# A change to a kernel

A Trainium2 kernel in raw Bass for eight cores. Each change is traced through the code before it is run; then its result is given, and at the end why.

## The inputs

From the reference program:

~~~python
kernel_name = 'mk_seq_postln_d1_jaxref_1024_255f34'
def setup_inputs(seed: int = 0):
    np.random.seed(seed)
    _w = jnp.asarray
    def _L0_attn_setup():
        import jax, jax.numpy as jnp
        import numpy as np
        D_MODEL = 1024
        N_HEADS = 16
        D_HEAD = D_MODEL // N_HEADS
        BLOCK = 128
        B, T = (2, 2048)
        def _flash_attention(Q, K, V, block_size, scale):
            Bb, H, Tt, d = Q.shape
            n_blocks = Tt // block_size
            Kb = K.reshape(Bb, H, n_blocks, block_size, d).transpose(2, 0, 1, 3, 4)
            Vb = V.reshape(Bb, H, n_blocks, block_size, d).transpose(2, 0, 1, 3, 4)
            starts = jnp.arange(n_blocks) * block_size
            q_pos = jnp.arange(Tt)
            def step(carry, xs):
                m, l, acc = carry
                kb, vb, st = xs
                scores = scale * jnp.einsum('bhtd,bhsd->bhts', Q, kb)
                kv_pos = st + jnp.arange(block_size)
                future = kv_pos[None, :] > q_pos[:, None]
                scores = jnp.where(future[None, None], -jnp.inf, scores)
                m_new = jnp.maximum(m, jnp.max(scores, axis=-1, keepdims=True))
                p = jnp.exp(scores - m_new)
                corr = jnp.exp(m - m_new)
                l = corr * l + jnp.sum(p, axis=-1, keepdims=True)
                acc = corr * acc + jnp.einsum('bhts,bhsd->bhtd', p, vb)
                return ((m_new, l, acc), None)
            m0 = jnp.full((Bb, H, Tt, 1), -jnp.inf, dtype=jnp.float32)
            l0 = jnp.zeros((Bb, H, Tt, 1), dtype=jnp.float32)
            a0 = jnp.zeros((Bb, H, Tt, d), dtype=jnp.float32)
            (m, l, acc), _ = jax.lax.scan(step, (m0, l0, a0), (Kb, Vb, starts))
            return acc / jnp.maximum(l, 1e-12)
        key = jax.random.key(seed)
        ks = jax.random.split(key, 5)
        x = jax.random.normal(ks[0], (B, T, D_MODEL), dtype=jnp.float32)
        def init_w(k):
            return jax.random.normal(k, (D_MODEL, D_MODEL), dtype=jnp.float32) / np.sqrt(D_MODEL).astype(np.float32)
        return {'x': x, 'Wq': init_w(ks[1]), 'Wk': init_w(ks[2]), 'Wv': init_w(ks[3]), 'Wo': init_w(ks[4])}
    _L0_attn_in = _L0_attn_setup()
    def _L0_ffn_setup():
        import jax, jax.numpy as jnp
        import numpy as np
        DIM = 1024
        HIDDEN = 3072
        SCALE = 1.0 / 127.0
        def _dequant(w_int, dtype):
            return w_int.astype(dtype) * jnp.asarray(SCALE, dtype)
        key = jax.random.key(seed)
        k_x, k_g, k_u, k_d = jax.random.split(key, 4)
        x = jax.random.normal(k_x, (4, 2048, DIM), dtype=jnp.float32)
        w_gate = jax.random.randint(k_g, (HIDDEN, DIM), -127, 128, dtype=jnp.int32)
        w_up = jax.random.randint(k_u, (HIDDEN, DIM), -127, 128, dtype=jnp.int32)
        w_down = jax.random.randint(k_d, (DIM, HIDDEN), -127, 128, dtype=jnp.int32)
        return {'x': x, 'w_gate': w_gate, 'w_up': w_up, 'w_down': w_down}
    _L0_ffn_in = _L0_ffn_setup()
    _d = {
        "L0_attn_x": _L0_attn_in["x"],
        "L0_attn_Wq": _L0_attn_in["Wq"],
        "L0_attn_Wk": _L0_attn_in["Wk"],
        "L0_attn_Wv": _L0_attn_in["Wv"],
        "L0_attn_Wo": _L0_attn_in["Wo"],
        "L0_ffn_w_gate": _L0_ffn_in["w_gate"],
        "L0_ffn_w_up": _L0_ffn_in["w_up"],
        "L0_ffn_w_down": _L0_ffn_in["w_down"],
    }
    _x0 = _d["L0_attn_x"]
    _d["L0_attn_x"] = jax.random.normal(jax.random.fold_in(jax.random.key(seed), 1), (4, 4096, 1024), dtype=_x0.dtype)
    del _x0
    return _d
~~~

## The kernel

This version passes the check below. Parts that the changes do not touch are left out, as marked.

~~~python
import numpy as np
import ml_dtypes
from contextlib import ExitStack
import concourse.bass as bass
import concourse.mybir as mybir
from concourse.bass_utils import run_bass_kernel_spmd
F32 = mybir.dt.float32
BF16 = mybir.dt.bfloat16
I32 = mybir.dt.int32
AF = mybir.ActivationFunctionType
AX = mybir.AxisListType
ALU = mybir.AluOpType
SBUF_BASE = 16512
FULL_CFG = dict(D=1024, NH=16, DH=64, HID=3072, T=4096, B=4,
                SCALE=0.125, QSCALE=1.0 / 127.0, EPS=1e-5)
# ... lines 16 to 33 left out
    def inc(self, instr, k=1):
        instr.then_inc(self.h, k)
        self.n += k
        return self.n
def wait(engine, sem, value):
    if value > 0:
        engine.wait_ge(sem.h, value)
def bank_steps(g):
    steps = []
    for kb in range(8 * g):
# ... lines 44 to 47 left out
    for base, m in ((own, 0), (oth, 1)):
        steps.append(([(base + 1, 128, 384, 0), (base + 3, 384, 128, 384)], (m, 384)))
    steps.append(([(own + 2, 256, 256, 0), (oth + 2, 256, 256, 256)], (2, 256)))
    return steps
def build_program(cfg):
    D, NH, HID, T = cfg["D"], cfg["NH"], cfg["HID"], cfg["T"]
    NCH = D // 128
    NHC = HID // 128
    TOWN = T // 2
    NTS = T // 512
    NBANK = TOWN // 512
    NPASS = NH // 2
    NTT = TOWN // 128
# ... lines 61 to 63 left out
    QS = cfg["QSCALE"]
    VW = 4 * 65
    EPS = float(cfg["EPS"])
    nc = bass.Bass("TRN2", target_bir_lowering=False, num_devices=1)
    pe, dve, act, pool, sp_q = nc.tensor, nc.vector, nc.scalar, nc.gpsimd, nc.sync
    xP = nc.dram_tensor("xP", [NTS, 128, NCH * 512], F32, kind="ExternalInput").ap()
    xtok = nc.dram_tensor("xtok", [TOWN, D], F32, kind="ExternalInput").ap()
    wqP = nc.dram_tensor("wqP", [NPASS, 128, NCH * 128], F32, kind="ExternalInput").ap()
    wkP = nc.dram_tensor("wkP", [NPASS, 128, NCH * 128], F32, kind="ExternalInput").ap()
    wvP = nc.dram_tensor("wvP", [NPASS // 2, 128, NCH * 256], F32, kind="ExternalInput").ap()
    woP = nc.dram_tensor("woP", [128, NCH * D], F32, kind="ExternalInput").ap()
    wguP = nc.dram_tensor("wguP", [NHC, 128, 2 * D], I32, kind="ExternalInput").ap()
    wdP = nc.dram_tensor("wdP", [128, NHC * D], I32, kind="ExternalInput").ap()
# ... lines 77 to 79 left out
    yout = nc.dram_tensor("yout", [TOWN, D], F32, kind="ExternalOutput").ap()
    linvd = nc.dram_tensor("linvd", [NPASS * NBANK, 1024], F32, kind="Internal").ap()
    wgub = nc.dram_tensor("wgub", [NHC, 128, 2 * D], BF16, kind="Internal").ap()
    wdb = nc.dram_tensor("wdb", [128, NHC * D], BF16, kind="Internal").ap()
    KB = 1024
    st = ExitStack()
    with st:
# ... lines 87 to 100 left out
        xb = [at_a(f"xb{i}", [128, NCH * 512], BF16) for i in range(NTS)]
        at_a = region(A0)
        x1 = [at_a(f"x1_{t}", [128, D], F32) for t in range(NTT)]
        at_b = region(B0)
        ofm = at_b("ofm", [128, NCH * TOWN], BF16)
        wkq = [at_b(f"wkq{i}", [128, NCH * 128], BF16) for i in range(4)]
        wkb, wqb = [wkq[2], wkq[0]], [wkq[3], wkq[1]]
        wvb = [at_b(f"wvb{i}", [128, NCH * 256], BF16) for i in range(2)]
        at_b = region(B0 + 32 * KB)
        wob = at_b("wob", [128, NCH * D], BF16)
        at_b = region(B0)
        wd = at_b("wd", [128, NHC * D], BF16)
        at_c = region(C0)
        kbuf = [at_c(f"kbuf{i}", [128, T], BF16) for i in range(2)]
        qbuf = [at_c(f"qbuf{i}", [128, TOWN], BF16) for i in range(2)]
        vbuf = [at_c(f"vbuf{i}", [128, 32 * VW], BF16) for i in range(2)]
        at_c = region(C0)
        ybf = [at_c(f"ybf{i}", [128, D], BF16) for i in range(3)]
# ... lines 119 to 124 left out
        wgu = [at_c(f"wgu{i}", [128, 2 * D], BF16) for i in range(NWB)]
# ... lines 126 to 147 left out
        s_pe = Sem(st, nc, "s_pe")
        s_dve = Sem(st, nc, "s_dve")
        s_act = Sem(st, nc, "s_act")
        s_ini = Sem(st, nc, "s_ini")
        s_xb = [Sem(st, nc, f"s_xb{i}") for i in range(NTS)]
        s_wk = [Sem(st, nc, f"s_wk{i}") for i in range(2)]
        s_wq = [Sem(st, nc, f"s_wq{i}") for i in range(2)]
        s_wv = [Sem(st, nc, f"s_wv{i}") for i in range(2)]
# ... lines 156 to 158 left out
        s_wo = Sem(st, nc, "s_wo")
        s_x1 = [Sem(st, nc, f"s_x1{i}") for i in range(4)]
# ... lines 161 to 170 left out
        for i in range(2):
            ones_at = vbuf[i][:, :].rearrange("p (k c) -> p k c", c=65)[:, :, 64:65]
# ... lines 173 to 175 left out
        wk_at, wq_at, wv_at = {}, {}, {}
        def load_wk(p):
            wk_at[p] = s_wk[p % 2].inc(pool.dma_start(wkb[p % 2][:, :], wkP[p]), 16)
        def load_wq(p):
            wq_at[p] = s_wq[p % 2].inc(pool.dma_start(wqb[p % 2][:, :], wqP[p]), 16)
        def load_wv(v):
            wv_at[v] = s_wv[v % 2].inc(pool.dma_start(wvb[v % 2][:, :], wvP[v]), 16)
        def load_x(ts):
            s_xb[ts].inc(pool.dma_start(xb[ts][:, :], xP[ts]), 16)
# ... lines 185 to 187 left out
        load_wv(0)
        for ts in range(1, NTS):
            load_x(ts)
        load_wk(1)
        load_wq(1)
        load_wv(1)
        att_ps = ExitStack()
        sps = [att_ps.enter_context(nc.psum_tensor(f"sps{i}", [128, 1024], F32))
               for i in range(2)]
        ops = att_ps.enter_context(nc.psum_tensor("ops", [65, 1024], F32))
        pp = [att_ps.enter_context(nc.psum_tensor(f"pp{i}", [128, 512], F32))
              for i in range(2)]
# ... lines 200 to 210 stand in the diff
            wait(pe, s_wk[p % 2], wk_at[p])
            wait(pe, s_xb[ts], 16)
            for c in range(NCH):
                mm = pe.matmul(pp[i][:, :], wkb[p % 2][:, c * 128:(c + 1) * 128],
                               xb[ts][:, c * 512:(c + 1) * 512],
                               start=(c == 0), stop=(c == NCH - 1))
                if c < NCH - 1:
                    yield 1.0
            s_pe.inc(mm)
            wait(dve, s_pe, s_pe.n)
            s_dve.inc(dve.tensor_copy(kbuf[p % 2][:, ts * 512:(ts + 1) * 512], pp[i][:, :]))
            pp_free[i] = s_dve.n
            k_ready[p] = s_dve.n
            yield 1.0
        def q_group(p, g):
            i = next_pp()
            wait(pe, s_dve, pp_free[i])
            wait(pe, s_wq[p % 2], wq_at[p])
            wait(pe, s_xb[2 * g], 16)
            for c in range(NCH):
                mm = pe.matmul(pp[i][:, :], wqb[p % 2][:, c * 128:(c + 1) * 128],
                               xb[2 * g][:, c * 512:(c + 1) * 512],
                               start=(c == 0), stop=(c == NCH - 1))
                if c < NCH - 1:
                    yield 1.0
            s_pe.inc(mm)
            wait(dve, s_pe, s_pe.n)
            s_dve.inc(dve.tensor_scalar_mul(qbuf[p % 2][:, g * 512:(g + 1) * 512],
                                            pp[i][:, :], cfg["SCALE"]))
            pp_free[i] = s_dve.n
            q_ready[p] = s_dve.n
            yield 1.0
        def v_group(v, ts, half):
            i = next_pp()
            wait(pe, s_dve, pp_free[i])
            wait(pe, s_wv[v % 2], wv_at[v])
            wait(pe, s_xb[ts], 16)
            for b in range(2):
                t0 = (2 * half + b) * 128
                for c in range(NCH):
                    mm = pe.matmul(pp[i][:, b * 256:(b + 1) * 256],
                                   xb[ts][:, c * 512 + t0:c * 512 + t0 + 128],
                                   wvb[v % 2][:, c * 256:(c + 1) * 256],
                                   start=(c == 0), stop=(c == NCH - 1))
                    if b == 0 or c < NCH - 1:
                        yield 0.52
            s_pe.inc(mm)
            wait(dve, s_pe, s_pe.n)
            kb = ts * 4 + half * 2
            dst = vbuf[v % 2][:, kb * VW:(kb + 2) * VW].rearrange(
                "p (k c) -> p k c", c=65)[:, :, 0:64]
            src = pp[i][:, :].rearrange("p (k c) -> p k c", c=64)
            s_dve.inc(dve.tensor_copy(dst, src))
# ... lines 264 to 337 stand in the diff
        act_c = [0]
        e8_free = [0]
        def squares(p, part):
            src = (kbuf[p % 2][:, 0:2048], kbuf[p % 2][:, 2048:4096], qbuf[p % 2][:, :])[part]
            wait(dve, s_dve, max(k_ready[p], q_ready.get(p, 0)))
            wait(dve, s_pe, sq_free[0])
            for h in range(2):
                s_dve.inc(dve.tensor_mul(sq[:, h * 1024:(h + 1) * 1024],
                                         src[:, h * 1024:(h + 1) * 1024],
                                         src[:, h * 1024:(h + 1) * 1024]))
            sq_at[0] = s_dve.n
        def norms(p, part):
            i = next_pp()
            wait(pe, s_dve, max(pp_free[i], sq_at[0], preset))
            for j in range(4):
                mm = pe.matmul(pp[i][32 * j:32 * j + 32, :], onesb[:, :],
                               sq[:, j * 512:(j + 1) * 512], start=True, stop=True)
            s_pe.inc(mm)
            sq_free[0] = s_pe.n
            wait(dve, s_pe, s_pe.n)
            s_dve.inc(dve.reduce_max(red[:, part:part + 1], pp[i][:, :], axis=AX.X))
            pp_free[i] = s_dve.n
            nrm_at[part] = s_dve.n
# ... lines 361 to 369 left out
        def gather_max(p):
            i = next_pp()
            wait(pe, s_dve, max(pp_free[i], sq_at[1]))
            e8_free[0] = s_pe.inc(pe.matmul(pp[i][:, 0:8], onesf[:, :], e8[:, :],
# ... lines 374 to 376 left out
            s_dve.inc(dve.reduce_max(kq[:, 0:2], pp[i][:, 0:8].rearrange(
                "p (a b) -> p a b", a=2), axis=AX.X))
            pp_free[i] = s_dve.n
            sq_at[1] = s_dve.n
        def roots(p):
# ... lines 382 to 386 left out
            c_ready[p] = s_dve.inc(dve.scalar_tensor_tensor(
                cbias[p % 2][:, 0:1], kq[:, 0:1], -1.0, kq[:, 1:2],
                op0=ALU.mult, op1=ALU.mult))
        pending = []
        tick = [0]
        pieces = [(wgub[n], wguP[n]) for n in range(NHC)]
        pieces += [(wdb[:, n * 2 * D:(n + 1) * 2 * D], wdP[:, n * 2 * D:(n + 1) * 2 * D])
                   for n in range(NHC // 2)]
        def convert_piece():
            if pieces:
                to, of = pieces.pop(0)
                wait(pool, s_pe, s_pe.n)
                s_cv.inc(pool.dma_start(to, of), 16)
        def wo_load(n):
            s_wo.inc(pool.dma_start(wob[:, n * D:(n + 1) * D], woP[:, n * D:(n + 1) * D]), 16)
        def x1_load(t, x_done):
            wait(pool, s_pe, x_done)
            s_x1[t // 4].inc(pool.dma_start(x1[t][:, :], xtok[t * 128:(t + 1) * 128, :]), 16)
        def x_done(tiles):
            for k, t in enumerate(range(2 * tiles[0], 2 * tiles[-1] + 2)):
                pending.append((tick[0] + 1 + 3 * k, lambda t=t, n=s_pe.n: x1_load(t, n)))
# ... lines 408 to 457 stand in the diff
            if ts % 2 == 0:
                for _ in q_group(0, ts // 2):
                    pass
            if ts < NTS - 1:
                for h in range(2):
                    for _ in v_group(0, ts, h):
                        pass
            if ts == NTS // 2:
                squares(0, 0)
            if ts == NTS // 2 + 1:
                norms(0, 0)
# ... lines 469 to 479 stand in the diff
        norms(0, 1)
        squares(0, 2)
        for _ in v_group(0, NTS - 1, 1):
# ... lines 483 to 489 stand in the diff
        for p in range(NPASS):
            for g in range(NBANK):
                bs = bank_steps(g)
                for n, (segs, mask) in enumerate(bs):
                    plan.append(dict(p=p, g=g, unit=p * NBANK + g, segs=segs, mask=mask,
                                     first=(n == 0), last=(n == len(bs) - 1),
                                     opens=(g == 0 and n == 0)))
        exp_at = {}
        pt_at = {}
        pv_at = {}
        evac_at = [0]
        wo_ready = {}
        def scores(j):
            s = plan[j]
            p, g = s["p"], s["g"]
            buf = sps[j % 2]
            kt, qt = kbuf[p % 2], qbuf[p % 2]
            if j >= 2:
                wait(pe, s_act, exp_at[j - 2])
            if s["opens"]:
                wait(pe, s_dve, max(k_ready[p], q_ready[p]))
            for kb, q0, w, so in s["segs"]:
                for h in range(2):
                    r = slice(64 * h, 64 * h + 64)
                    mm = pe.matmul(buf[:, h * 512 + so:h * 512 + so + w],
                                   kt[r, kb * 128:kb * 128 + 128],
                                   qt[r, g * 512 + q0:g * 512 + q0 + w],
                                   start=True, stop=True)
            s_pe.inc(mm)
            wait(act, s_pe, s_pe.n)
            if s["opens"]:
                wait(act, s_dve, c_ready[p])
# ... lines 522 to 524 left out
        def masks(j):
            s = plan[j]
            if s["mask"] is None:
                return
            kind, stride = s["mask"]
            wait(dve, s_act, exp_at[j])
            if j == 0:
                wait(dve, s_ini, s_ini.n)
            t = pt[j % NPT][:, :]
            m = mk[:, kind * 512:(kind + 1) * 512]
            if stride == 1:
                tv = t.rearrange("p (h q) -> p h q", h=2)[:, :, 0:128]
                mv_ = m[:, 0:256].rearrange("p (h q) -> p h q", h=2)
            else:
                tv = t.rearrange("p (h b q) -> p h b q", h=2, q=128)[:, :, 0:4:stride // 128, :]
                mv_ = m.rearrange("p (h b q) -> p h b q", h=2, q=128)
            s_dve.inc(dve.tensor_mul(tv, tv, mv_))
            pt_at[j] = (s_dve, s_dve.n)
        def values(j, half_turn, turn_of_heads):
            s = plan[j]
            p = s["p"]
            vt = vbuf[(p // 2) % 2]
            if half_turn == 0:
                wait(pe, pt_at[j][0], pt_at[j][1])
# ... lines 549 to 554 stand in the diff
                    h = half ^ turn_of_heads
                    r = slice(64 * half, 64 * half + 64)
                    c0 = kb * VW + (2 * (p % 2) + h) * 65
                    mm = pe.matmul(ops[:, h * 512 + q0:h * 512 + q0 + w],
                                   vt[r, c0:c0 + 65],
                                   pt[j % NPT][r, h * 512 + so:h * 512 + so + w],
                                   start=(s["first"] and half_turn == 0),
                                   stop=(s["last"] and half_turn == 1),
                                   skip_group_check=True)
            pv_at[j] = s_pe.inc(mm)
# ... lines 565 to 587 left out
        def unit_scale(u):
            k = 0
            p, g = u // NBANK, u % NBANK
            o = ostg[u % NOS]
            wait(dve, s_lb[k], s_lb[k].n)
            for h in range(2):
                s_dve.inc(dve.tensor_mul(
                    ofm[64 * h:64 * h + 64, p * TOWN + g * 512:p * TOWN + g * 512 + 512],
# ... lines 596 to 598 left out
            wo_ready[u] = s_dve.n
        def moments(t, h, ready):
            xv = x1[t][:, h * 512:(h + 1) * 512]
            wait(dve, s_dve, ready)
            s_dve.inc(dve.bn_stats(st6[t % 2][:, 6 * h:6 * h + 6], xv))
        def mean_var(t):
            m = mv[t]
            wait(dve, s_dve, s_dve.n)
            s_dve.inc(dve.bn_aggr(m[:, 0:2], st6[t % 2][:, :]))
            wait(dve, s_dve, s_dve.n)
            return s_dve.inc(dve.tensor_scalar_mul(m[:, 4:5], m[:, 0:1], -1.0))
        ybf_free = [0] * 3
        ybf_at, x1T_at, ln_ready = {}, {}, {}
        early_next = [0]
        over = [False]
        def rstd_early(t):
            m = mv[t]
            wait(act, s_dve, ln_ready[t])
            s_act.inc(act.activation(m[:, 5:6], m[:, 1:2], AF.Ln, bias=epsc[:, 0:1]))
            wait(act, s_act, s_act.n)
            ln_ready[t] = s_act.inc(act.activation(m[:, 2:3], m[:, 5:6], AF.Exp, scale=-0.5))
        def ybf_early(t):
            m = mv[t]
            wait(dve, s_act, ln_ready[t])
            s_dve.inc(dve.tensor_mul(m[:, 3:4], m[:, 4:5], m[:, 2:3]))
            wait(dve, s_dve, s_dve.n)
            wait(dve, s_pe, ybf_free[t % 3])
# ... lines 626 to 663 stand in the diff
            wait(pe, ybf_at[t][0], ybf_at[t][1])
            wait(pe, s_dve, pp_free[i])
            tp = pp[i][:, :].bitcast(BF16)
            for c in range(NCH):
                mm = pe.transpose(tp[:, c * 128:(c + 1) * 128],
                                  ybf[t % 3][:, c * 128:(c + 1) * 128], ident[:, :])
            ybf_free[t % 3] = s_pe.inc(mm)
            wait(dve, s_pe, s_pe.n)
            dst = x1T[g][:, :].rearrange("p (c q) -> p c q", c=NCH)[:, :, k * 128:(k + 1) * 128]
            n = s_dve.inc(dve.tensor_copy(dst, tp.rearrange("p (c q) -> p c q", c=NCH)))
            x1T_at[g] = (s_dve, n)
            pp_free[i] = n
            yield LAST
        def early_tiles():
            while early_next[0] < 8 and not over[0]:
                t = early_next[0]
                if (NPASS - 1) * NBANK + t // 4 not in wo_ready:
# ... lines 681 to 704 stand in the diff
            if done["last"]:
                u = done["unit"]
                unit_out(u, j)
                late = (6, 13) if done["g"] == NBANK - 1 else (8, 18)
                pending.append((tick[0] + late[0], lambda u=u: unit_recip(u)))
                pending.append((tick[0] + late[1], lambda u=u: unit_scale(u)))
                pending.sort(key=lambda e: e[0])
            if done["p"] < NPASS - 1 and j % 13 == 12:
                convert_piece()
            n = j - (NJ - 136)
            if 0 <= n < 48 and n % 8 == 2:
                wait(pool, s_pe, s_pe.n)
                wo_load(2 + n // 8)
            if n in (68, 70):
                wait(pool, s_pe, s_pe.n)
                wo_load((n - 68) // 2)
        NJ = len(plan)
        periods = []
        for first in (j for j in range(NJ) if plan[j]["first"]):
            left = len(bank_steps(plan[first]["g"]))
            parts = -(-left // 3)
            j = first
            for n in range(parts):
                size = -(-left // (parts - n))
                periods.append(list(range(j, j + size)))
                j += size
                left -= size
        periods += [[], []]
        scores(0)
        scores(1)
        begun, fresh = [], []
        for n, now in enumerate(periods):
            heads = n % 2
            tick[0] = now[-1] if now else NJ
# ... lines 739 to 779 stand in the diff
        att_act = s_act.n
        att_dve = s_dve.n
        att_ps.close()
        dps = [[st.enter_context(nc.psum_tensor(f"dps{i}_{h}", [128, 512], F32))
                for h in range(2)] for i in range(2)]
        ups = [st.enter_context(nc.psum_tensor(f"ups{i}", [128, 512], F32)) for i in range(2)]
        gps = st.enter_context(nc.psum_tensor("gps", [128, 512], F32))
        tps = st.enter_context(nc.psum_tensor("tps", [128, 1024], BF16))
        dps_free = [[(s_act, att_act)] * 2, [(s_act, att_act)] * 2]
# ... lines 789 to 798 left out
        def out_proj(t):
            g, i = t // 4, t % 2
            if t % 4 == 0:
                wait(pe, s_dve, max(wo_ready[p * NBANK + g] for p in range(NPASS)))
                if t == 0:
                    wait(pe, s_wo, s_wo.n)
            for h in range(2):
                wait(pe, dps_free[i][h][0], dps_free[i][h][1])
                for kc in range(NCH):
                    mm = pe.matmul(dps[i][h][:, :],
                                   ofm[:, kc * TOWN + t * 128:kc * TOWN + t * 128 + 128],
                                   wob[:, kc * D + h * 512:kc * D + h * 512 + 512],
                                   start=(kc == 0), stop=(kc == NCH - 1))
                s_pe.inc(mm)
                wait(dve, s_pe, s_pe.n)
                if h == 0:
                    wait(dve, s_x1[t // 4], s_x1[t // 4].n)
                xv = x1[t][:, h * 512:(h + 1) * 512]
                s_dve.inc(dve.tensor_add(xv, dps[i][h][:, :], xv))
                dps_free[i][h] = (s_dve, s_dve.n)
                moments(t, h, s_dve.n)
            ln_ready[t] = mean_var(t)
        def normalised(t):
            rstd_shift(t, ln_ready[t])
            wait(act, s_pe, ybf_free[t % 3])
            n = s_act.inc(act.activation(ybf[t % 3][:, :], x1[t][:, :], AF.Identity,
                                         bias=mv[t][:, 3:4], scale=mv[t][:, 2:3]))
            ybf_at[t] = (s_act, n)
        def turn(t):
            g, k = t // 4, t % 4
            wait(pe, ybf_at[t][0], ybf_at[t][1])
            wait(pe, tps_free[0][0], tps_free[0][1])
            for c in range(NCH):
                mm = pe.transpose(tps[:, c * 128:(c + 1) * 128],
                                  ybf[t % 3][:, c * 128:(c + 1) * 128], ident[:, :])
            ybf_free[t % 3] = s_pe.inc(mm)
            wait(act, s_pe, s_pe.n)
            dst = x1T[g][:, :].rearrange("p (c q) -> p c q", c=NCH)[:, :, k * 128:(k + 1) * 128]
            src = tps[:, :].rearrange("p (c q) -> p c q", c=NCH)
            x1T_at[g] = (s_act, s_act.inc(act.copy(dst, src)))
# ... lines 839 to 842 left out
        def load_wgu():
            n = wgu_next[0]
            if n >= NBANK * NHC:
# ... lines 846 to 851 left out
        def load_wd():
            n = wd_next[0]
            if n < 6:
                s_wd[n].inc(pool.dma_start(wd[:, n * 4 * D:(n + 1) * 4 * D],
                                           wdb[:, n * 4 * D:(n + 1) * 4 * D]), 16)
                wd_next[0] += 1
        wait(pool, s_cv, s_cv.n)
        for _ in range(NWB):
            load_wgu()
        first_late = early_next[0]
        turned = max(first_late - 1, 0)
        for t in range(first_late, NTT):
            if t == first_late + 1:
                settle(NJ + 6)
            if t == NTT - 4:
                settle(NJ + 100)
            out_proj(t)
            while turned <= t - 2:
# ... lines 870 to 879 left out
        def gate_up(g):
            xt = x1T[g]
            wait(pe, x1T_at[g][0], x1T_at[g][1])
            for hc in range(NHC):
# ... lines 884 to 888 left out
                if n == 0:
                    wait(pe, s_dve, max(pp_free))
                for c in range(NCH):
                    mm = pe.matmul(gps[:, :], wgu[i][:, c * 128:(c + 1) * 128],
                                   xt[:, c * 512:(c + 1) * 512],
                                   start=(c == 0), stop=(c == NCH - 1))
                g_done = s_pe.inc(mm)
                wait(pe, s_dve, ups_free[j])
                for c in range(NCH):
                    mm = pe.matmul(ups[j][:, :], wgu[i][:, D + c * 128:D + (c + 1) * 128],
                                   xt[:, c * 512:(c + 1) * 512],
                                   start=(c == 0), stop=(c == NCH - 1))
                wgu_free[i] = s_pe.inc(mm)
# ... lines 902 to 915 left out
        def finish_tile(t):
            rstd_shift(t, ln2_ready[t])
            if t == NTT - 1:
                both = s_act.n
                s_act.inc(act.activation(x1[t][:, 0:512], x1[t][:, 0:512], AF.Identity,
                                         bias=mv[t][:, 3:4], scale=mv[t][:, 2:3]))
                wait(sp_q, s_act, s_act.n)
                s_out.inc(sp_q.dma_start(yout[t * 128:(t + 1) * 128, 0:512],
                                         x1[t][:, 0:512]), 16)
                wait(dve, s_act, both)
                s_dve.inc(dve.tensor_scalar(x1[t][:, 512:D], x1[t][:, 512:D], mv[t][:, 2:3],
                                            mv[t][:, 3:4], ALU.mult, ALU.add))
                wait(sp_q, s_dve, s_dve.n)
                s_out.inc(sp_q.dma_start(yout[t * 128:(t + 1) * 128, 512:D],
# ... lines 930 to 935 left out
        def down(g):
            preload_table_set(nc, "natural_log_exp_and_others")
            for k in range(4):
                t = 4 * g + k
                i = t % 2
                for h in range(2):
                    wait(pe, dps_free[i][h][0], dps_free[i][h][1])
                    for hc in range(NHC):
# ... lines 944 to 947 left out
                        mm = pe.matmul(dps[i][h][:, :],
# ... lines 949 to 953 left out
                    xv = x1[t][:, h * 512:(h + 1) * 512]
                    wait(dve, ybf_at[t][0], ybf_at[t][1])
# ... lines 956 to 974 left out
def make_core_inputs(cfg, x, wq, wk, wv, wo, wg, wu, wd):
    bf = ml_dtypes.bfloat16
    tril = np.triu(np.ones((128, 128), np.float32))
    D, HID, T = cfg["D"], cfg["HID"], cfg["T"]
# ... lines 979 to 997 left out
    for c in range(2 * cfg["B"]):
        b, H = c // 2, c % 2
        cols = np.concatenate([np.arange(g * 128, (g + 1) * 128) for g in _own_blocks(cfg, H)])
# ... lines 1001 to 1011 left out
def assemble_output(cfg, results):
    T, D, B = cfg["T"], cfg["D"], cfg["B"]
    out = np.empty((B, T, D), np.float32)
    for c, r in enumerate(results):
        b, H = c // 2, c % 2
        cols = np.concatenate([np.arange(g * 128, (g + 1) * 128) for g in _own_blocks(cfg, H)])
        out[b, cols, :] = np.asarray(r["yout"])
    return out
def kernel(L0_attn_x, L0_attn_Wq, L0_attn_Wk, L0_attn_Wv, L0_attn_Wo,
           L0_ffn_w_gate, L0_ffn_w_up, L0_ffn_w_down):
    cfg = FULL_CFG
# ... lines 1023 to 1031 left out
    return assemble_output(cfg, res.results)
~~~

## The check

Each version is built for the chip and then run in the instruction-level simulator with its race detector on. The run must end, and the outputs must be finite and agree with the reference within bounds. A version can fail by a data race, a semaphore race, a deadlock, NaN or inf, wrong values, a read of memory that it has not written, or a refusal by the build. The simulator fills memory that was never written with NaN and refuses most reads of bytes that still belong to an earlier tile.

## Change 1, to the kernel above

~~~diff
--- before.py
+++ after.py
@@ -200,11 +200,14 @@
         PIECE, LAST, WAITS = 1, 2, 3
         pp_free = [0, 0]
         pp_turn = [0]
+        opened = [None]
         def next_pp():
-            i = pp_turn[0] % 2
+            if opened[0] is not None:
+                return 1 - opened[0]["bank"]
             pp_turn[0] += 1
-            return i
+            return pp_turn[0] % 2
         k_ready, q_ready, v_ready, c_ready = {}, {}, {}, {}
+        v_done = {0: 2 * NTS}
         def k_group(p, ts):
             i = next_pp()
             wait(pe, s_dve, pp_free[i])
@@ -264,74 +267,72 @@
             pp_free[i] = s_dve.n
             v_ready[v] = s_dve.n
             yield 0.52
-        def halves(outs, lhs, rhs, turns, first, last):
-            for half in range(2):
-                n = half ^ turns
-                r = slice(64 * half, 64 * half + 64)
-                mm = pe.matmul(outs[n], lhs[n][r, :], rhs[n][r, :], start=first, stop=last,
-                               skip_group_check=True)
-            return mm
-        def kq_pair(w, w_sem, w_value, tiles, evacuate):
-            for i in range(2):
+        def turn_on(new):
+            old = opened[0]
+            if new is not None:
+                i = next_pp()
                 wait(pe, s_dve, pp_free[i])
-                wait(pe, s_xb[tiles[i]], 16)
-            wait(pe, w_sem, w_value)
-            for turns in range(2):
-                if turns == 1:
-                    wait(pe, s_pe, flipped)
-                for c in range(NCH):
-                    wc = w[:, c * 128:(c + 1) * 128]
-                    mm = halves([pp[0][:, :], pp[1][:, :]], [wc, wc],
-                                [xb[t][:, c * 512:(c + 1) * 512] for t in tiles],
-                                turns, turns == 0 and c == 0, turns == 1 and c == NCH - 1)
+                for sem, value in new["waits"]:
+                    wait(pe, sem, value)
+                new["bank"] = i
+            if old is not None:
+                wait(pe, s_pe, old["began"])
+            for c in range(NCH):
+                for group, r in ((new, slice(0, 64)), (old, slice(64, 128))):
+                    if group is None:
+                        continue
+                    mms = group["mms"]
+                    each = len(mms) // NCH
+                    for n in range(c * each, (c + 1) * each):
+                        cols, lhs, rhs = mms[n]
+                        mm = pe.matmul(pp[group["bank"]][:, cols], lhs[r, :], rhs[r, :],
+                                       start=(group is new and n == 0),
+                                       stop=(group is old and n == len(mms) - 1),
+                                       skip_group_check=True)
                     if c == NCH - 1:
-                        flipped = s_pe.inc(mm)
-                        if turns == 1:
-                            for i in range(2):
-                                wait(dve, s_pe, flipped)
-                                pp_free[i] = evacuate(i)
-                    if c % 4 == 3:
-                        yield PIECE
-        def k_pair(p, ts):
-            def evacuate(i):
+                        group["began"] = s_pe.inc(mm)
+                if c == NCH - 1 and old is not None:
+                    wait(dve, s_pe, old["began"])
+                    pp_free[old["bank"]] = old["finish"](pp[old["bank"]])
+                if c == NCH - 1:
+                    opened[0] = new
+                if c % 4 == 3:
+                    yield PIECE
+        def k_begin(p, ts):
+            def finish(bank):
                 k_ready[p] = s_dve.inc(dve.tensor_copy(
-                    kbuf[p % 2][:, (ts + i) * 512:(ts + i + 1) * 512], pp[i][:, :]))
+                    kbuf[p % 2][:, ts * 512:(ts + 1) * 512], bank[:, :]))
                 return s_dve.n
-            return kq_pair(wkb[p % 2], s_wk[p % 2], wk_at[p], (ts, ts + 1), evacuate)
-        def q_pair(p, g):
-            def evacuate(i):
+            w = wkb[p % 2]
+            mms = [(slice(0, 512), w[:, c * 128:(c + 1) * 128],
+                    xb[ts][:, c * 512:(c + 1) * 512]) for c in range(NCH)]
+            return turn_on(dict(mms=mms, finish=finish,
+                                waits=[(s_xb[ts], 16), (s_wk[p % 2], wk_at[p])]))
+        def q_begin(p, g):
+            def finish(bank):
                 q_ready[p] = s_dve.inc(dve.tensor_scalar_mul(
-                    qbuf[p % 2][:, (g + i) * 512:(g + i + 1) * 512], pp[i][:, :], cfg["SCALE"]))
+                    qbuf[p % 2][:, g * 512:(g + 1) * 512], bank[:, :], cfg["SCALE"]))
                 return s_dve.n
-            return kq_pair(wqb[p % 2], s_wq[p % 2], wq_at[p], (2 * g, 2 * g + 2), evacuate)
-        def v_quad(v, ts):
-            for i in range(2):
-                wait(pe, s_dve, pp_free[i])
-            wait(pe, s_xb[ts], 16)
-            wait(pe, s_wv[v % 2], wv_at[v])
-            for turns in range(2):
-                if turns == 1:
-                    wait(pe, s_pe, flipped)
-                for b in range(2):
-                    for c in range(NCH):
-                        wc = wvb[v % 2][:, c * 256:(c + 1) * 256]
-                        t0 = [c * 512 + (2 * i + b) * 128 for i in range(2)]
-                        mm = halves([pp[i][:, b * 256:(b + 1) * 256] for i in range(2)],
-                                    [xb[ts][:, t:t + 128] for t in t0], [wc, wc], turns,
-                                    turns == 0 and b == 0 and c == 0,
-                                    turns == 1 and c == NCH - 1)
-                    if b == 1:
-                        flipped = s_pe.inc(mm)
-                        if turns == 1:
-                            for i in range(2):
-                                wait(dve, s_pe, flipped)
-                                kb = ts * 4 + i * 2
-                                dst = vbuf[v % 2][:, kb * VW:(kb + 2) * VW].rearrange(
-                                    "p (k c) -> p k c", c=65)[:, :, 0:64]
-                                src = pp[i][:, :].rearrange("p (k c) -> p k c", c=64)
-                                pp_free[i] = s_dve.inc(dve.tensor_copy(dst, src))
-                            v_ready[v] = s_dve.n
-                    yield PIECE
+            w = wqb[p % 2]
+            mms = [(slice(0, 512), w[:, c * 128:(c + 1) * 128],
+                    xb[2 * g][:, c * 512:(c + 1) * 512]) for c in range(NCH)]
+            return turn_on(dict(mms=mms, finish=finish,
+                                waits=[(s_xb[2 * g], 16), (s_wq[p % 2], wq_at[p])]))
+        def v_begin(v, ts, half):
+            def finish(bank):
+                kb = ts * 4 + half * 2
+                dst = vbuf[v % 2][:, kb * VW:(kb + 2) * VW].rearrange(
+                    "p (k c) -> p k c", c=65)[:, :, 0:64]
+                src = bank[:, :].rearrange("p (k c) -> p k c", c=64)
+                v_ready[v] = s_dve.inc(dve.tensor_copy(dst, src))
+                v_done[v] = v_done.get(v, 0) + 1
+                return s_dve.n
+            mms = [(slice(b * 256, b * 256 + 256),
+                    xb[ts][:, c * 512 + (2 * half + b) * 128:c * 512 + (2 * half + b) * 128 + 128],
+                    wvb[v % 2][:, c * 256:(c + 1) * 256])
+                   for b in range(2) for c in range(NCH)]
+            return turn_on(dict(mms=mms, finish=finish,
+                                waits=[(s_xb[ts], 16), (s_wv[v % 2], wv_at[v])]))
         sq_free = [0]
         sq_at = [0, 0]
         nrm_at = [0, 0, 0]
@@ -408,50 +409,61 @@
             pending.sort(key=lambda e: e[0])
         def filler(p):
             n = p + 1
-            if n >= NPASS:
-                return
             v = (p + 2) // 2
-            tiles = []
+            groups = []
             if 2 * v < NPASS:
                 lo = 0 if p % 2 == 0 else NTS // 2
-                tiles = list(range(lo, lo + NTS // 2))
-            def some_values():
-                if tiles:
-                    yield from v_quad(v, tiles.pop(0))
-            yield from k_pair(n, 0)
-            yield from k_pair(n, 2)
+                groups = [(v, ts, h) for ts in range(lo, lo + NTS // 2) for h in range(2)]
+            def some_values(count):
+                for _ in range(count):
+                    if groups:
+                        yield from v_begin(*groups.pop(0))
+            yield from k_begin(n, 0)
+            if p % 2 == 0 and 0 < v < NPASS // 2:
+                wait(pool, s_pe, s_pe.n)
+                load_wv(v)
+            for ts in (1, 2, 3):
+                yield from k_begin(n, ts)
+            yield from q_begin(n, 0)
             squares(n, 0)
-            yield from q_pair(n, 0)
+            yield from q_begin(n, 1)
+            norms(n, 0)
+            yield LAST
+            yield from k_begin(n, 4)
             if n == NPASS - 1:
                 x_done(range(0, 4))
-            norms(n, 0)
+            for ts in (5, 6, 7):
+                yield from k_begin(n, ts)
+            yield from q_begin(n, 2)
+            squares(n, 1)
+            yield from q_begin(n, 3)
+            norms(n, 1)
             yield LAST
-            yield from k_pair(n, 4)
-            yield from k_pair(n, 6)
-            squares(n, 1)
-            yield from q_pair(n, 2)
+            if groups:
+                yield from some_values(1)
+            else:
+                yield from turn_on(None)
+            squares(n, 2)
             if n == NPASS - 1:
                 x_done(range(4, 8))
             if n + 2 < NPASS:
                 wait(pool, s_pe, s_pe.n)
                 load_wk(n + 2)
                 load_wq(n + 2)
-            norms(n, 1)
-            squares(n, 2)
-            yield LAST
-            yield from some_values()
+            yield from some_values(2)
             norms(n, 2)
             spread(n)
             yield LAST
-            yield from some_values()
+            yield from some_values(1)
             gather_max(n)
             yield LAST
-            yield from some_values()
+            yield from some_values(1)
             roots(n)
-            yield from some_values()
-            if p % 2 == 1 and v + 1 < NPASS // 2:
-                wait(pool, s_pe, s_pe.n)
-                load_wv(v + 1)
+            yield from some_values(3)
+        def fillers():
+            for p in range(NPASS - 1):
+                yield from filler(p)
+            yield from early_tiles()
         for ts in range(NTS):
             for _ in k_group(0, ts):
                 pass
@@ -469,11 +481,12 @@
         wait(pool, s_pe, s_pe.n)
         load_wk(2)
         load_wq(2)
-        work = filler(0)
+        work = fillers()
         def fill(pieces_now):
             for _ in range(pieces_now):
                 if next(work, None) != PIECE:
-                    return
+                    return False
+            return True
         squares(0, 1)
         for _ in v_group(0, NTS - 1, 0):
             pass
@@ -483,7 +496,7 @@
             pass
         norms(0, 2)
         spread(0)
-        fill(4)
+        fill(2)
         gather_max(0)
         roots(0)
         plan = []
@@ -549,6 +562,8 @@
                 if s["first"]:
                     wait(pe, s_dve, evac_at[0])
                 if s["opens"]:
+                    while v_done[p // 2] < 2 * NTS:
+                        next(work)
                     wait(pe, s_dve, v_ready[p // 2])
             for kb, q0, w, so in s["segs"]:
                 for half in range(2):
@@ -626,38 +641,27 @@
             n = s_dve.inc(dve.tensor_scalar(ybf[t % 3][:, :], x1[t][:, :], m[:, 2:3], m[:, 3:4],
                                             ALU.mult, ALU.add))
             ybf_at[t] = (s_dve, n)
-        def early_tile(t):
+        def early_half(t, h):
             g = t // 4
-            for i in range(2):
-                wait(pe, s_dve, pp_free[i])
-            if t % 4 == 0:
-                wait(pe, s_dve, max(wo_ready[p * NBANK + g] for p in range(NPASS)))
-                wait(pe, s_wo, s_wo.n)
-            for turns in range(2):
-                if turns == 1:
-                    wait(pe, s_pe, flipped)
-                for kc in range(NCH):
-                    ot = ofm[:, kc * TOWN + t * 128:kc * TOWN + t * 128 + 128]
-                    mm = halves([pp[0][:, :], pp[1][:, :]], [ot, ot],
-                                [wob[:, kc * D + h * 512:kc * D + h * 512 + 512]
-                                 for h in range(2)],
-                                turns, turns == 0 and kc == 0, turns == 1 and kc == NCH - 1)
-                    if kc == NCH - 1:
-                        flipped = s_pe.inc(mm)
-                        if turns == 1:
-                            wait(dve, s_pe, flipped)
-                            wait(dve, s_x1[g], 64)
-                            for h in range(2):
-                                xv = x1[t][:, h * 512:(h + 1) * 512]
-                                pp_free[h] = s_dve.inc(dve.tensor_add(xv, pp[h][:, :], xv))
-                            for h in range(2):
-                                moments(t, h, pp_free[h])
-                    if kc % 4 == 3:
-                        yield PIECE
-            ln_ready[t] = mean_var(t)
-            pending.append((tick[0] + 3, lambda: rstd_early(t)))
-            pending.append((tick[0] + 5, lambda: ybf_early(t)))
-            pending.sort(key=lambda e: e[0])
+            def finish(bank):
+                if h == 0:
+                    wait(dve, s_x1[g], 64)
+                xv = x1[t][:, h * 512:(h + 1) * 512]
+                free = s_dve.inc(dve.tensor_add(xv, bank[:, :], xv))
+                moments(t, h, free)
+                if h == 1:
+                    ln_ready[t] = mean_var(t)
+                    pending.append((tick[0] + 3, lambda: rstd_early(t)))
+                    pending.append((tick[0] + 5, lambda: ybf_early(t)))
+                    pending.sort(key=lambda e: e[0])
+                return free
+            waits = []
+            if t % 4 == 0 and h == 0:
+                waits = [(s_dve, max(wo_ready[p * NBANK + g] for p in range(NPASS))),
+                         (s_wo, s_wo.n)]
+            mms = [(slice(0, 512), ofm[:, kc * TOWN + t * 128:kc * TOWN + t * 128 + 128],
+                    wob[:, kc * D + h * 512:kc * D + h * 512 + 512]) for kc in range(NCH)]
+            return turn_on(dict(mms=mms, finish=finish, waits=waits))
         def early_turn(t):
             g, k = t // 4, t % 4
             i = next_pp()
@@ -681,24 +685,25 @@
                     yield WAITS
                     continue
                 early_next[0] += 1
-                yield from early_tile(t)
-                if t > 0:
-                    while t - 1 not in ybf_at:
-                        yield WAITS
-                    yield from early_turn(t - 1)
+                yield from early_half(t, 0)
+                yield from early_half(t, 1)
+                if t > 1:
+                    yield from turned_early(t - 2)
+            yield from turn_on(None)
+            if early_next[0] > 1:
+                yield from turned_early(early_next[0] - 2)
+        def turned_early(t):
+            while t not in ybf_at:
+                yield WAITS
+            yield from early_turn(t)
         def settle(now):
             while pending and pending[0][0] <= now:
                 pending.pop(0)[1]()
         def look_ahead(j):
-            nonlocal work
             if j >= NJ:
                 return
-            s = plan[j]
-            if s["opens"] and j > 0:
-                for _ in work:
-                    pass
-                p = s["p"]
-                work = filler(p) if p < NPASS - 1 else early_tiles()
+            while plan[j]["p"] not in c_ready:
+                next(work)
             scores(j)
         def finished(j):
             done = plan[j]
@@ -739,41 +744,47 @@
             new_bank = bool(fresh) and plan[fresh[0]]["first"] and fresh[0] > 0
             if begun:
                 wait(pe, s_pe, pv_at[begun[-1]])
-            for j in begun[:1]:
-                values(j, 1, heads)
-                finished(j)
-            for j in now[:1]:
-                look_ahead(j + 2)
-                masks(j)
-            for j in begun[1:]:
-                values(j, 1, heads)
-                finished(j)
-            if not new_bank:
-                for j in fresh[:1]:
+            pieces_now = 2
+            if now and plan[now[0]]["p"] == NPASS - 2 and not new_bank and n % 8 != 4:
+                pieces_now = 1
+            def seconds(steps):
+                for j in steps:
+                    values(j, 1, heads)
+                    finished(j)
+            def firsts(steps):
+                for j in steps:
                     values(j, 0, heads)
-            for j in now[1:2]:
-                look_ahead(j + 2)
-                masks(j)
-            if not new_bank:
-                for j in fresh[1:]:
-                    values(j, 0, heads)
-                for j in now[2:]:
+            def following(steps):
+                for j in steps:
                     look_ahead(j + 2)
                     masks(j)
-            settle(tick[0])
-            fill(1 if now and plan[now[0]]["p"] == NPASS - 2 and not new_bank else 2)
             if new_bank:
-                for j in fresh[:1]:
-                    values(j, 0, heads)
-                for j in now[2:]:
-                    look_ahead(j + 2)
-                    masks(j)
-                for j in fresh[1:]:
-                    values(j, 0, heads)
+                seconds(begun)
+                following(now[:1])
+                settle(tick[0])
+                more = fill(1)
+                following(now[1:2])
+                if more and pieces_now > 1:
+                    fill(1)
+                firsts(fresh[:1])
+                following(now[2:])
+                firsts(fresh[1:])
+            else:
+                seconds(begun[:2])
+                following(now[:1])
+                seconds(begun[2:])
+                firsts(fresh[:2])
+                following(now[1:-1])
+                firsts(fresh[2:])
+                settle(tick[0])
+                more = fill(1)
+                following(now[1:][-1:])
+                if more and pieces_now > 1:
+                    fill(1)
             begun, fresh = fresh, now
         over[0] = True
-        for cost in work:
-            if cost == WAITS:
+        for got in work:
+            if got == WAITS:
                 settle(NJ + 5)
         settle(NJ + 5)
         att_pe = s_pe.n
~~~

### Trace

1. The diff in order.
 - `next_pp` returns the bank opposite the open group. `opened` and `v_done` are new.
 - `kq_pair` and `v_quad` become `turn_on` with `k_begin`, `q_begin` and `v_begin`. One group's rows 0-63 run beside the previous group's rows 64-127, in `pp[0]` and `pp[1]`.
 - `filler` is reordered. `load_wv` moves from odd `p` to even `p`. `fillers` chains all passes.
 - The prologue's `fill(4)` becomes `fill(2)`.
 - `values` drains `work` until `v_done` reaches 16.
 - `early_tile` becomes `early_half`, and turns lag by two tiles.
 - `look_ahead` pulls work until `c_ready`. The period body is reordered.

2. PSUM flags. A k group has 8 matmuls with `each`=1, and start falls at n=0 only. A v group has 16 with `each`=2. At c=0 n=0,1 write columns 0:256, and b=1 starts at n=8. The start at n=0 clears the bank's bits, so columns 256:512 find them clear and are overwritten first. The second half (`group is old`) carries no start and accumulates. The sums are right.

3. Do two row tiles meet in one bank? `new` sits in bank 1-b and `old` in bank b. Before rows 64-127 enter bank b, `wait(pe, s_pe, old["began"])` passes. The new bank was emptied under `wait(pe, s_dve, pp_free[i])`. `norms` and `gather_max` take 1-b, set `pp_free[i]`, and the next `turn_on` waits on it. After the prologue's `fill(2)`, `opened[0]` is set before the second yield, so `gather_max(0)` avoids the open bank. Closed.

4. Data readiness in `filler`. `squares(n, 0)` follows `q_begin(n, 0)`, which finished k tile 3. `squares(n, 1)` follows `q_begin(n, 2)`, which finished k tile 7. `squares(n, 2)` follows one more turn, which finished q 3. `load_wk(n + 2)` comes after that turn under `wait(pool, s_pe, s_pe.n)`. All hold.

5. Can chained fillers overwrite `kbuf` too soon? The printed 136 suggests 68 steps a pass, hence 2+5+7+10 = 24 periods. A filler with values has 40 PIECE and 4 LAST. Each LAST falls on the first call of its period and costs a whole one, giving 20+4 = 24 periods. `fill(2)` puts work one period ahead, so `k_begin(2, 0)` falls in period 23. It only finishes the preceding v group. The first `kbuf[0]` copy comes in period 24, when every pass 0 score has been issued. The DVE copy waits for a later `s_pe` value. Pass 6 begins the same way in period 143. No overwrite.

6. `v_done`: p=0 and p=1 give 8 groups each for v=1, 16 in all. The last finishes in `k_begin(3, 0)`, in period 47, before pass 2's first values. `v_done[1]` exists by then. The `while` loops end.

7. Weight loads for v. The new lines are `if p % 2 == 0 and 0 < v < NPASS // 2: wait(pool, s_pe, s_pe.n); load_wv(v)`, with `v = (p + 2) // 2`.
 - p=0 gives v=1, p=2 gives v=2, p=4 gives v=3, and p=6 gives v=4 (no load).
 - The removed lines loaded v+1 at odd p: 2 at p=1 and 3 at p=3.
 - The prologue still holds `load_wv(1)`. So `wvb[1]` is now loaded twice from `wvP[1]`: once in the prologue (`s_wv[1]` to 16) and once after `k_begin(1, 0)` (to 32).

8. Is the second load ordered after the first? Between them pool executes only `wait(pool, s_pe, ...)`. For that to imply the first landed, PE must have learned of it, for example by a wait on `s_wv[1]`. Its waits so far are on `s_wk[0]`, `s_wq[0]`, `s_xb[*]`, `s_wv[0]` and, in `k_begin(1, 0)`, `s_wk[1]`. `load_wk(1)` and `load_wq(1)` were issued before `load_wv(1)`, and their completion says nothing about it. The first reader is `v_begin(1, 0, 0)`, which waits `wv_at[1]`=32, after both. The Trainium skill's page "DMA: Bandwidth & Descriptors" states that two DMAs through the same engine or queue are not ordered and that only the completion semaphore orders them. Two writes to `wvb[1]` are therefore unordered.

9. Consequence of step 8. The bytes are identical, and 32 needs both DMAs complete, so values stay right and the semaphore target is unambiguous. What remains is a write-write overlap that a race detector should report. The later loads are safe: `load_wv(2)` into `wvb[0]` follows v=0 matmuls that waited `s_wv[0]`, and `load_wv(3)` follows v=1 matmuls that waited 32.

10. x1 over xb: `x_done(range(0, 4))` follows `k_begin(7, 4)`, where q 1 (the last reader of `xb[2]`) finished. The second call follows `turn_on(None)`. Wob chunks 6 and 7 over `wvb[1]` come in pass 6, after the last v group. Ordered by the captured `s_pe.n`.

11. Early tiles. `early_half(t, 1)` finishes in the turn of t+1, and `ybf_early(t)` comes 5 ticks later. Slot t%3 was freed by `early_turn(t-3)`, issued before tile t begins. The end turns tile `early_next[0] - 2`, and `turned = max(first_late - 1, 0)` picks up the last. With `over[0]` set, WAITS settles at NJ+5, which covers tick NJ plus 5.

12. Period order. Each `seconds` call comes no later relative to `following` than before, so `wait(act, s_pe, s_pe.n)` in `scores`, ahead of the write to `pt`, covers no fewer of the matmuls in `values` that read it. Lengths 1, 2 and 3 of `now` each cover all elements once. The last values issued in a period are still the `firsts`, so `pv_at[begun[-1]]` still separates row tiles in `ops`.

13. Weighing. The bank scheme, pacing and early tiles close. The one open place is the repeated `load_wv(1)` at p=0, a write over an in-flight write on every schedule as far as ordering goes, met before pass 0's first period ends. The remaining doubt is whether the detector treats DMAs from one queue as ordered. The likelier result is a data race on `wvb[1]`.

Verdict before the run: it fails with a data race (chance of passing: 36 in 100).

### Result

The version failed with a data race.

~~~text
RaceCondition: Single-core race (core 0)
WRITE(wvb1_73) without proper synchronization with prior op WRITE(wvb1_73) that updates s_wv1 to 16, but this WRITE only waited on s_wv1 >= 0. Both are SDMA packets (numbered per (queue, engine) ring, over the whole run, in the order their producers registered them): prior is packets on SWDGE queue 0 (qPoolDynamic) engines 0,1,2,3,4,5,6,7,8,9,10,11,12,13,14,15 (#13 on engine 0); current is packets on SWDGE queue 0 (qPoolDynamic) engines 0,1,2,3,4,5,6,7,8,9,10,11,12,13,14,15 (#16 on engine 0): same ring (engine 0), but no packet from #13 up to (not including) #16 carries DMB or WB, and a bit on [cut]
Prior Instruction I-167 :  PL DMACopy out=[dt.bfloat16@wvb1_73_set:[[2048, 128], [1, 2048]]] in=[dt.float32@wvP_set+262144:[[2048, 128], [1, 2048]]] queue=qPoolDynamic mode=Copy oob_is_err=True cce_op=AluOpType.bypass single_packet=False ant_dge_precooked=False  update:S[s_wv1]+=16
Current Instruction I-750 :  PL DMACopy out=[dt.bfloat16@wvb1_73_set:[[2048, 128], [1, 2048]]] in=[dt.float32@wvP_set+262144:[[2048, 128], [1, 2048]]] queue=qPoolDynamic mode=Copy oob_is_err=True cce_op=AluOpType.bypass single_packet=False ant_dge_precooked=False  update:S[s_wv1]+=16
~~~

## Trying a fix

Steps 7 to 9 found this fault. The message matches: I-167 is the prologue's `load_wv(1)`, I-750 the repeat at p=0, both writing `wvb1_73`, and the later waited only on `s_wv1 >= 0`. Its text is cut. One load must go; dropping the repeat keeps the moved schedule for v=2 and v=3.

~~~diff
--- before.py
+++ after.py
@@ -420,5 +420,5 @@
                         yield from v_begin(*groups.pop(0))
             yield from k_begin(n, 0)
-            if p % 2 == 0 and 0 < v < NPASS // 2:
+            if p % 2 == 0 and 1 < v < NPASS // 2:
                 wait(pool, s_pe, s_pe.n)
                 load_wv(v)
~~~

`wv_at[1]` is now 16, from the only load of v=1 in the prologue. `load_wv(2)` at p=2 and `load_wv(3)` at p=4 still precede their readers and follow PE waits on the earlier load of each buffer. No yield moves, so the period counts stand. The remaining risk is a second fault that the early race hid: the reuse of `kbuf` or `xb`, or the early tiles. The traced orderings make a pass likelier. Chance of passing: 77 in 100.

The patched version passed the check.

The run confirms that the fault is gone and that none hidden behind it shows in the simulator; the patched version was not run on a chip. The patch cures the fault: the second write no longer exists, and no wait is added. It drops only the load that the change added for `v` = 1; the load in the prologue stays. "One load must go" is too strict: a Pool wait for 16 on `s_wv[1]` before the repeat would also have ordered the two writes. Dropping the prologue's `load_wv(1)` instead would also leave a single write.

## Why change 1 failed

The deciding rule is on the Trainium skill's page "DMA: Bandwidth & Descriptors": one engine or queue does not order the writes of two DMAs; the completion semaphore does. Before the change `wvb[1]` was next written by `load_wv(3)` at `p` = 3, after matmuls that had waited on `s_wv[1]`.

On a chip (not run) no wrong value should follow. Both copies have the same source and the same cast, and the first reader waits for 32, which needs both complete. Only the checker objects.

The trace in hindsight. The forecast was right, with the real cause. Steps 7 and 8 decided it.

Step 8 is false in two details. "Between them pool executes only `wait(pool, s_pe, ...)`": Pool also issues `load_wk(2)` and `load_wq(2)`, which fits packets #13 and #16 on engine 0. "Its waits so far are on" leaves out `s_dve` (for example `wait(pe, s_dve, pp_free[i])`) and, once `scores(2)` is issued, `s_act`. None of these carries the completion of `s_wv[1]`.

Step 5 rested on a guess for the left-out lines of `bank_steps`. The first result settles step 13's doubt: between two writes, one queue does not count as order. It does not test the bank scheme; the patched version keeps that scheme and passes.

To carry over. When a buffer load moves to another iteration of a loop, list every (iteration, index) pair against the loads the prologue keeps. A repeated load is an unordered write even with identical bytes, unless the issuing engine is ordered behind the first load's completion.
